# A change to a kernel

A Trainium2 kernel in Tile for eight cores. Each change is traced through the code before it is run; then its result is given, and at the end why.

## The inputs

From the reference program:

~~~python
kernel_name = 'mk_perceiver_d1_seqx_r2_7343de'
~~~

The reference program's inputs, by name, type and shape, before any split over the cores:

~~~text
x: bfloat16 [16, 64, 512]
ctx_1024: bfloat16 [16, 1601, 512]
L0_xattn_Wq: bfloat16 [512, 512]
L0_xattn_bq: bfloat16 [512]
L0_xattn_Wkv: bfloat16 [512, 1024]
L0_xattn_bkv: bfloat16 [1024]
L0_xattn_Wout: bfloat16 [512, 512]
L0_xattn_bout: bfloat16 [512]
L0_attn_Wq: bfloat16 [512, 512]
L0_attn_Wk: bfloat16 [512, 512]
L0_attn_Wv: bfloat16 [512, 512]
L0_attn_Wo: bfloat16 [512, 512]
L0_ffn_w1: bfloat16 [8, 2048, 512]
L0_ffn_w2: bfloat16 [8, 512, 1024]
L0_ffn_router_w: bfloat16 [8, 512]
~~~

## The kernel

This version passes the check below.

~~~python
import concourse.bass as bass
from concourse import mybir
from concourse.masks import make_identity
BF = mybir.dt.bfloat16
F32 = mybir.dt.float32
AF = mybir.ActivationFunctionType
ALU = mybir.AluOpType
AX = mybir.AxisListType
GROUPS = [list(range(8))]
SCALE = 32 ** -0.5
LC = 1601
NJ = 13
def input_shard_spec():
    a = ("core_a", "core_b", "hbm")
    return {
        "x": (a, None, None),
        "ctx_1024": (a, None, None),
        "L0_ffn_w1": (a, None, None),
        "L0_ffn_w2": (a, None, None),
    }
class K:
    pass
def setup(tc, ins, k):
    nc = tc.nc
    w = k.w
    k.x16 = [w.tile([64, 512], BF, name=f"x16_{b}") for b in range(2)]
    for b in range(2):
        nc.scalar.dma_start(out=k.x16[b][:], in_=ins["x"][b])
    k.wkv = w.tile([128, 4, 512, 2], BF, name="wkv")
    nc.sync.dma_start(
        out=k.wkv[:].rearrange("p k c two -> p k (c two)"),
        in_=ins["L0_xattn_Wkv"].rearrange("(k p) c -> p k c", p=128),
    )
    k.wq = w.tile([128, 4, 512], BF, name="wq")
    nc.sync.dma_start(out=k.wq[:], in_=ins["L0_xattn_Wq"].rearrange("(k p) c -> p k c", p=128))
    k.ctxT = []
    for b in range(2):
        row = []
        for c in range(4):
            n = 512 if c < 3 else 80
            row.append(k.cx.tile([128, 4, n], BF, name=f"ctxT{b}_{c}"))
        k.ctxT.append(row)
    def load_ctx(b):
        for c in range(4):
            t0, n = (c * 512, 512) if c < 3 else (LC - 80, 80)
            nc.sync.dma_start_transpose(out=k.ctxT[b][c][:], in_=ins["ctx_1024"][b, t0 : t0 + n, :])
    k.bk = w.tile([128, 4, 2], BF, name="bk")
    nc.scalar.dma_start(out=k.bk[:], in_=ins["L0_xattn_bkv"].rearrange("(g p two) -> p g two", p=128, two=2))
    k.bq = w.tile([1, 512], BF, name="bq")
    nc.scalar.dma_start(out=k.bq[:], in_=ins["L0_xattn_bq"].rearrange("(o c) -> o c", o=1))
    k.bout = w.tile([1, 512], BF, name="bout")
    nc.scalar.dma_start(out=k.bout[:], in_=ins["L0_xattn_bout"].rearrange("(o c) -> o c", o=1))
    k.bkvrow = w.tile([1, 1024], BF, name="bkvrow")
    nc.scalar.dma_start(out=k.bkvrow[:], in_=ins["L0_xattn_bkv"].rearrange("(o c) -> o c", o=1))
    k.rw = w.tile([8, 512], BF, name="rw")
    nc.scalar.dma_start(out=k.rw[:], in_=ins["L0_ffn_router_w"][:, :])
    load_ctx(0)
    k.wo = w.tile([128, 2, 2, 512], BF, name="wout")
    wsrc = ins["L0_xattn_Wout"].rearrange("(g p hh d) c -> g hh p d c", g=2, p=4, hh=2, d=32)
    for g in range(2):
        for hh in range(2):
            for p in range(4):
                nc.scalar.dma_start(out=k.wo[32 * p : 32 * p + 32, g, hh, :], in_=wsrc[g, hh, p])
    load_ctx(1)
    k.lin = {}
    for nm in ("Wq", "Wk", "Wv", "Wo"):
        t = w.tile([128, 4, 512], BF, name="lin" + nm)
        nc.sync.dma_start_transpose(out=t[:], in_=ins["L0_attn_" + nm][:, :])
        k.lin[nm] = t
    k.w1T = w.tile([128, 4, 2048], BF, name="w1T")
    for i in range(4):
        nc.sync.dma_start_transpose(
            out=k.w1T[:, :, i * 512 : (i + 1) * 512], in_=ins["L0_ffn_w1"][0, i * 512 : (i + 1) * 512, :]
        )
    k.w2T = w.tile([128, 8, 512], BF, name="w2T")
    nc.sync.dma_start_transpose(out=k.w2T[:], in_=ins["L0_ffn_w2"][0])
    k.ident = w.tile([128, 128], BF, name="ident")
    make_identity(nc, k.ident[:])
    k.id64 = w.tile([128, 64], BF, name="id64")
    nc.vector.tensor_add(k.id64[:], k.ident[:, 0:64], k.ident[:, 64:128])
    k.ones = w.tile([1, 128], BF, name="ones")
    nc.vector.memset(k.ones[:], 1.0)
    k.onecol = w.tile([128, 1], BF, name="onecol")
    nc.vector.memset(k.onecol[:], 1.0)
    k.hm = w.tile([128, 4], F32, name="hm")
    nc.vector.memset(k.hm[:], 0.0)
    for r in range(4):
        nc.vector.memset(k.hm[32 * r : 32 * r + 32, r : r + 1], 1.0)
    k.nhalf = w.tile([128, 1], F32, name="nhalf")
    nc.vector.memset(k.nhalf[:], -0.5)
    k.wv = w.tile([128, 4, 512], BF, name="wv")
    nc.gpsimd.tensor_copy(k.wv[:], k.wkv[:, :, :, 1])
    k.bk32 = w.tile([128, 4], F32, name="bk32")
    nc.vector.tensor_copy(k.bk32[:], k.bk[:, :, 0])
def layernorm(tc, k, src, out_bf, pool, tag):
    nc = tc.nc
    st = pool.tile([64, nc.vector.BN_STATS_DIM], F32, name="st_" + tag, tag="st")
    nc.vector.bn_stats(st[:], src)
    mv = pool.tile([64, nc.vector.BN_AGGR_DIM], F32, name="mv_" + tag, tag="mv")
    nc.vector.bn_aggr(mv[:], st[:])
    ve = pool.tile([64, 2], F32, name="ve_" + tag, tag="ve")
    nc.vector.tensor_scalar(ve[:, 0:1], mv[:, 1:2], 1e-5, None, op0=ALU.add)
    nc.gpsimd.tensor_tensor(ve[:, 1:2], ve[:, 0:1], k.nhalf[0:64, :], op=ALU.pow)
    nc.vector.tensor_scalar(out_bf, src, mv[:, 0:1], ve[:, 1:2], op0=ALU.subtract, op1=ALU.mult)
def transpose64(tc, k, src, dst, psum):
    nc = tc.nc
    tp = psum.tile([128, 4, 64], BF, name="tp", tag="c")
    for i in range(4):
        nc.tensor.transpose(tp[:, i, :], src[:, i * 128 : (i + 1) * 128], k.ident[0:64, 0:64])
    nc.vector.tensor_copy(dst, tp[:])
def queries(tc, k):
    nc = tc.nc
    k.xnT = k.w.tile([128, 4, 2, 64], BF, name="xn1T")
    for b in range(2):
        xn = k.t.tile([64, 512], BF, name="xn1", tag="xn")
        layernorm(tc, k, k.x16[b][:], xn[:], k.t, f"q{b}")
        transpose64(tc, k, xn, k.xnT[:, :, b, :], k.psM)
    k.QT = k.w.tile([128, 4, 2, 64], BF, name="QT")
    qp = k.psM.tile([128, 4, 128], F32, name="qp", tag="c")
    for g in range(4):
        for kt in range(4):
            nc.tensor.matmul(
                qp[:, g, :],
                lhsT=k.wq[:, kt, g * 128 : (g + 1) * 128],
                rhs=k.xnT[:, kt].rearrange("p b t -> p (b t)"),
                start=(kt == 0),
                stop=False,
            )
        nc.tensor.matmul(qp[:, g, :], lhsT=k.bq[:, g * 128 : (g + 1) * 128], rhs=k.ones[:], start=False, stop=True)
    nc.vector.tensor_copy(k.QT[:].rearrange("p g b t -> p g (b t)"), qp[:])
def residual_bias(tc, k):
    nc = tc.nc
    bvp = k.psM.tile([128, 4], F32, name="bvp", tag="c")
    bvperm = k.t.tile([1, 2, 2, 4, 32], BF, name="bvperm", tag="bvperm")
    nc.vector.tensor_copy(
        bvperm[:].rearrange("o g hh p d -> o g p hh d"),
        k.bkvrow[:].rearrange("o (g p hh d two) -> o g p hh d two", g=2, p=4, hh=2, two=2)[:, :, :, :, :, 1],
    ) if False else None
    src = k.bkvrow[:].rearrange("o (g p hh d two) -> o g p hh d two", g=2, p=4, hh=2, two=2)
    for g in range(2):
        for hh in range(2):
            nc.vector.tensor_copy(bvperm[:, g, hh], src[:, g, :, hh, :, 1])
    for g in range(2):
        for hh in range(2):
            i = g * 2 + hh
            nc.tensor.matmul(
                bvp[:, i : i + 1],
                lhsT=bvperm[:, g, hh].rearrange("o p d -> o (p d)"),
                rhs=k.ones[:, 0:1],
                start=True,
                stop=True,
            )
    bvc = k.w.tile([128, 4, 64], BF, name="bvc")
    nc.vector.tensor_copy(bvc[:], bvp[:].unsqueeze(2).to_broadcast([128, 4, 64]))
    rp = k.psM.tile([64, 512], F32, name="rp", tag="c")
    for i in range(4):
        nc.tensor.matmul(rp[:], lhsT=bvc[:, i, :], rhs=k.wo[:, i // 2, i % 2, :], start=(i == 0), stop=False)
    nc.tensor.matmul(rp[:], lhsT=k.ones[:, 0:64], rhs=k.bout[:], start=False, stop=True)
    k.xres = []
    for b in range(2):
        xr = k.w.tile([64, 512], F32, name=f"xres{b}")
        nc.vector.tensor_add(xr[:], rp[:], k.x16[b][:])
        k.xres.append(xr)
def attention(tc, k, b):
    nc = tc.nc
    KT, V = k.KT[b], k.V[b]
    O = k.psA.tile([128, 8, 33], F32, name=f"O{b}", tag="O")
    def kproj(c):
        src = k.ctxT[b][c]
        s0, n, t0 = (0, 512, c * 512) if c < 3 else (15, 65, 1536)
        for g in range(4):
            p = k.psM.tile([128, 512], F32, name="kp", tag="kv")
            for kt in range(4):
                nc.tensor.matmul(
                    p[:, 0:n],
                    lhsT=k.wkv[:, kt, g * 128 : (g + 1) * 128, 0],
                    rhs=src[:, kt, s0 : s0 + n],
                    start=(kt == 0),
                    stop=(kt == 3),
                )
            nc.vector.tensor_scalar(KT[:, g, t0 : t0 + n], p[:, 0:n], k.bk32[:, g : g + 1], None, op0=ALU.add)
    def vproj(jt):
        c = jt // 4
        s0, n = ((jt % 4) * 128, 128) if jt < 12 else (15, 65)
        src = k.ctxT[b][c]
        p = k.psM.tile([128, 512], F32, name="vp", tag="kv")
        for kt in range(4):
            nc.tensor.matmul(
                p[0:n, :], lhsT=src[:, kt, s0 : s0 + n], rhs=k.wv[:, kt, :], start=(kt == 0), stop=(kt == 3)
            )
        nc.vector.tensor_copy(V[0:n, jt, :, 0:32], p[0:n, :].rearrange("p (h d) -> p h d", d=32))
    def scores(u):
        jts = [2 * u, 2 * u + 1] if u < 6 else [12]
        n = 128 if u < 6 else 65
        m = len(jts)
        S = k.psA.tile([128, 4, 2, 4, 64], F32, name="S", tag="S")
        for ji, jt in enumerate(jts):
            for g in range(4):
                for r in range(4):
                    nc.tensor.matmul(
                        S[0:n, r, ji, g, :],
                        lhsT=KT[32 * r : 32 * r + 32, g, jt * 128 : jt * 128 + n],
                        rhs=k.QT[32 * r : 32 * r + 32, g, b, :],
                        start=True,
                        stop=True,
                    )
        P = k.pp.tile([128, 4, 2, 4, 64], BF, name="P", tag="P")
        nc.scalar.activation(P[0:n, :, 0:m], S[0:n, :, 0:m], AF.Exp, scale=SCALE)
        return P, jts, n
    def pv(P, jts, n):
        for ji, jt in enumerate(jts):
            for g in range(4):
                for r in range(4):
                    hh, p = r % 2, 2 * g + r // 2
                    nc.tensor.matmul(
                        O[64 * hh : 64 * hh + 64, p, :],
                        lhsT=P[0:n, r, ji, g, :],
                        rhs=V[0:n, jt, 4 * g + r, :],
                        start=(jt == 0 and g == 0 and r < 2),
                        stop=(jt == 12 and g == 3 and r >= 2),
                        skip_group_check=True,
                    )
    prev = None
    for c in range(4):
        kproj(c)
        for u in ((2 * c, 2 * c + 1) if c < 3 else (6,)):
            cur = scores(u)
            for jt in cur[1]:
                vproj(jt)
            if prev is not None:
                pv(*prev)
            prev = cur
    pv(*prev)
    ri = k.t.tile([128, 8], F32, name="ri", tag="ri")
    nc.vector.reciprocal(ri[:], O[:, :, 32])
    On = k.t.tile([128, 8, 32], BF, name="On", tag="On")
    nc.vector.tensor_tensor(On[:], O[:, :, 0:32], ri[:].unsqueeze(2).to_broadcast([128, 8, 32]), op=ALU.mult)
    return On
def featuremap(tc, k, src, dst, n, shape, tag):
    nc = tc.nc
    mn = k.t.tile(shape, F32, name="fm_mn" + tag, tag="fm_mn" + tag)
    nc.vector.tensor_scalar(mn[:], src, 0.0, None, op0=ALU.min)
    ex = k.t.tile(shape, F32, name="fm_ex" + tag, tag="fm_ex" + tag)
    nc.scalar.activation(ex[:], mn[:], AF.Exp)
    nc.vector.scalar_tensor_tensor(dst, src, 0.0, ex[:], op0=ALU.max, op1=ALU.add)
def chain(tc, k, b, On):
    nc = tc.nc
    ps = k.psM
    tp = ps.tile([128, 2, 128], BF, name="tpo", tag="c")
    for g in range(2):
        nc.tensor.transpose(tp[:, g, :], On[:, 4 * g : 4 * g + 4, :].rearrange("q p d -> q (p d)"), k.ident[:])
    OT = k.t.tile([128, 2, 128], BF, name="OT", tag="OT")
    nc.vector.tensor_copy(OT[:], tp[:])
    xp = ps.tile([64, 512], F32, name="xp", tag="c")
    for g in range(2):
        for hh in range(2):
            nc.tensor.matmul(
                xp[:],
                lhsT=OT[:, g, 64 * hh : 64 * hh + 64],
                rhs=k.wo[:, g, hh, :],
                start=(g == 0 and hh == 0),
                stop=(g == 1 and hh == 1),
            )
    x1 = k.t.tile([64, 512], F32, name="x1", tag="x1")
    nc.vector.tensor_add(x1[:], xp[:], k.xres[b][:])
    xn = k.t.tile([64, 512], BF, name="xn2", tag="xn")
    layernorm(tc, k, x1[:], xn[:], k.t, f"a{b}")
    xT = k.t.tile([128, 4, 64], BF, name="xn2T", tag="xnT")
    transpose64(tc, k, xn, xT[:], ps)
    kp = ps.tile([64, 512], F32, name="lkp", tag="kv")
    for kt in range(4):
        nc.tensor.matmul(kp[:], lhsT=xT[:, kt, :], rhs=k.lin["Wk"][:, kt, :], start=(kt == 0), stop=(kt == 3))
    kf = k.t.tile([64, 512], BF, name="kf", tag="kf")
    featuremap(tc, k, kp[:], kf[:], 64, [64, 512], "k")
    vp = ps.tile([64, 512], F32, name="lvp", tag="kv")
    for kt in range(4):
        nc.tensor.matmul(vp[:], lhsT=xT[:, kt, :], rhs=k.lin["Wv"][:, kt, :], start=(kt == 0), stop=(kt == 3))
    vb = k.t.tile([64, 512], BF, name="vb", tag="vb")
    nc.scalar.activation(vb[:], vp[:], AF.Copy)
    qp = ps.tile([128, 4, 64], F32, name="lqp", tag="c")
    for g in range(4):
        for kt in range(4):
            nc.tensor.matmul(
                qp[:, g, :],
                lhsT=k.lin["Wq"][:, kt, g * 128 : (g + 1) * 128],
                rhs=xT[:, kt, :],
                start=(kt == 0),
                stop=(kt == 3),
            )
    qf = k.t.tile([128, 4, 64], BF, name="qf", tag="qf")
    featuremap(tc, k, qp[:], qf[:], 128, [128, 4, 64], "q")
    kvp = ps.tile([128, 4, 4, 32], F32, name="kvp", tag="kv")
    ksp = ps.tile([128, 4], F32, name="ksp", tag="kv")
    for g in range(4):
        nc.tensor.matmul(
            kvp[:, g].rearrange("p h d -> p (h d)"),
            lhsT=kf[:, g * 128 : (g + 1) * 128],
            rhs=vb[:, g * 128 : (g + 1) * 128],
            start=True,
            stop=True,
        )
        nc.tensor.matmul(
            ksp[:, g : g + 1], lhsT=kf[:, g * 128 : (g + 1) * 128], rhs=k.onecol[0:64, :], start=True, stop=True
        )
    kvbd = k.t.tile([128, 4, 4, 32], BF, name="kvbd", tag="kvbd")
    hm = k.hm[:].unsqueeze(2).to_broadcast([128, 4, 32])
    for g in range(4):
        nc.vector.tensor_tensor(kvbd[:, g], kvp[:, g], hm, op=ALU.mult)
    ksbd = k.t.tile([128, 4, 4], BF, name="ksbd", tag="ksbd")
    nc.vector.tensor_tensor(
        ksbd[:],
        ksp[:].unsqueeze(2).to_broadcast([128, 4, 4]),
        k.hm[:].unsqueeze(1).to_broadcast([128, 4, 4]),
        op=ALU.mult,
    )
    npm = ps.tile([64, 512], F32, name="npm", tag="kv")
    dpm = ps.tile([64, 16], F32, name="dpm", tag="c")
    for g in range(4):
        nc.tensor.matmul(
            npm[:, g * 128 : (g + 1) * 128],
            lhsT=qf[:, g, :],
            rhs=kvbd[:, g].rearrange("p h d -> p (h d)"),
            start=True,
            stop=True,
        )
        nc.tensor.matmul(dpm[:, g * 4 : g * 4 + 4], lhsT=qf[:, g, :], rhs=ksbd[:, g, :], start=True, stop=True)
    rd = k.t.tile([64, 16], F32, name="rd", tag="rd")
    nc.vector.tensor_scalar(rd[:], dpm[:], 1e-6, None, op0=ALU.add)
    nc.vector.reciprocal(rd[:], rd[:])
    at = k.t.tile([64, 16, 32], BF, name="at", tag="at")
    nc.vector.tensor_tensor(
        at[:],
        npm[:].rearrange("p (h d) -> p h d", d=32),
        rd[:].unsqueeze(2).to_broadcast([64, 16, 32]),
        op=ALU.mult,
    )
    aT = k.t.tile([128, 4, 64], BF, name="aT", tag="xnT")
    transpose64(tc, k, at[:].rearrange("p h d -> p (h d)"), aT[:], ps)
    op = ps.tile([64, 512], F32, name="lop", tag="c")
    for kt in range(4):
        nc.tensor.matmul(op[:], lhsT=aT[:, kt, :], rhs=k.lin["Wo"][:, kt, :], start=(kt == 0), stop=(kt == 3))
    x2 = k.t.tile([64, 512], F32, name="x2", tag="x2")
    nc.vector.tensor_add(x2[:], op[:], x1[:])
    x2b = k.t.tile([64, 512], BF, name="x2b", tag="x2b")
    nc.gpsimd.tensor_copy(x2b[:], x2[:])
    x3 = k.t.tile([64, 512], BF, name="xn3", tag="xn")
    layernorm(tc, k, x2[:], x3[:], k.t, f"f{b}")
    pay = k.w.tile([128, 4, 64], BF, name=f"pay{b}")
    transpose64(tc, k, x3, pay[:], ps)
    xl = ps.tile([128, 256], F32, name="xl", tag="c")
    for hh in range(2):
        nc.tensor.matmul(
            xl[64 * hh : 64 * hh + 64, :],
            lhsT=k.ident[0:64, 0:64],
            rhs=x2b[:, hh * 256 : (hh + 1) * 256],
            start=True,
            stop=True,
        )
    k.x2l[b] = k.w.tile([128, 256], BF, name=f"x2l{b}")
    nc.vector.tensor_copy(k.x2l[b][:], xl[:])
    return pay
def allgather(tc, k, every, mine, pat):
    with tc.collective(replica_groups=GROUPS, shared_outs=[every], sems=1) as cc:
        (r,) = cc.sems
        inc = cc.remote_dma_broadcast_einops(every, mine, remote_sem=r, repeat=pat)
        cc.wait_inc(r, inc, acquire=[every])
def alltoall(tc, k, recv, send, pat):
    with tc.collective(replica_groups=GROUPS, shared_outs=[recv], sems=1) as cc:
        (r,) = cc.sems
        inc = cc.remote_dma_broadcast_einops(recv, send, remote_sem=r, rearrange=pat)
        cc.wait_inc(r, inc, acquire=[recv])
def router(tc, k, b, pay):
    nc = tc.nc
    gp = k.psM.tile([128, 8], F32, name="gp", tag="c")
    for hh in range(2):
        for kt in range(4):
            nc.tensor.matmul(
                gp[64 * hh : 64 * hh + 64, :],
                lhsT=pay[:, kt, :],
                rhs=k.rwT[:, kt, :],
                start=(kt == 0),
                stop=(kt == 3),
            )
    lg = k.t.tile([128, 8], F32, name="lg", tag="lg")
    nc.vector.tensor_copy(lg[:], gp[:])
    mx = k.t.tile([128, 8], F32, name="mx", tag="mx")
    nc.vector.max(mx[:], lg[:])
    sh = k.t.tile([128, 8], F32, name="sh", tag="sh")
    nc.vector.tensor_scalar(sh[:], lg[:], mx[:, 0:1], None, op0=ALU.subtract)
    ex = k.t.tile([128, 8], F32, name="rex", tag="rex")
    sm = k.t.tile([128, 1], F32, name="rsm", tag="rsm")
    nc.scalar.activation(ex[:], sh[:], AF.Exp, accum_out=sm[:])
    nc.vector.reciprocal(sm[:], sm[:])
    cb = k.t.tile([128, 8], F32, name="cb", tag="cb")
    nc.vector.scalar_tensor_tensor(cb[:], lg[:], mx[:, 1:2], ex[:], op0=ALU.is_ge, op1=ALU.mult)
    nc.vector.tensor_scalar(cb[:], cb[:], sm[:, 0:1], 0.5, op0=ALU.mult, op1=ALU.mult)
    D = k.w.tile([128, 8, 64], BF, name=f"D{b}")
    for e in range(8):
        nc.vector.tensor_scalar(D[:, e, :], k.id64[:], cb[:, e : e + 1], None, op0=ALU.mult)
    return D
def ffn(tc, k, b, every):
    nc = tc.nc
    y = k.fy.tile([128, 8, 512], BF, name="y", tag="y")
    for i in range(8):
        gp = k.psF.tile([128, 512], F32, name="gate", tag="g")
        up = k.psF.tile([128, 512], F32, name="up", tag="u")
        for dst, off in ((gp, 0), (up, 1024)):
            for kt in range(4):
                nc.tensor.matmul(
                    dst[:],
                    lhsT=k.w1T[:, kt, off + i * 128 : off + (i + 1) * 128],
                    rhs=every[:, :, kt, :],
                    start=(kt == 0),
                    stop=(kt == 3),
                )
        th = k.fy.tile([128, 512], BF, name="th", tag="th")
        nc.scalar.activation(th[:], gp[:], AF.Tanh, scale=0.5)
        sg = k.fy.tile([128, 512], F32, name="sg", tag="sg")
        nc.vector.scalar_tensor_tensor(sg[:], th[:], 1.0, gp[:], op0=ALU.add, op1=ALU.mult)
        nc.vector.tensor_tensor(y[:, i, :], sg[:], up[:], op=ALU.mult)
    send = k.fy.tile([128, 8, 256], BF, name="ysend", tag="ysend")
    for cp in range(4):
        o2 = k.psM.tile([128, 2, 256], F32, name="o2", tag="kv")
        for ci in range(2):
            c = cp * 2 + ci
            for kt in range(8):
                for hh in range(2):
                    nc.tensor.matmul(
                        o2[64 * hh : 64 * hh + 64, ci, :],
                        lhsT=y[:, kt, c * 64 : (c + 1) * 64],
                        rhs=k.w2T[:, kt, hh * 256 : (hh + 1) * 256],
                        start=(ci == 0 and kt == 0),
                        stop=(ci == 1 and kt == 7),
                        skip_group_check=True,
                    )
        if cp % 2 == 0:
            nc.vector.tensor_copy(send[:, cp * 2 : cp * 2 + 2, :], o2[:])
        else:
            nc.scalar.activation(send[:, cp * 2 : cp * 2 + 2, :], o2[:], AF.Copy)
    return send
def finish(tc, k, b, recv, D, out):
    nc = tc.nc
    fp = k.psM.tile([128, 256], F32, name="fp", tag="c")
    for e in range(8):
        for hh in range(2):
            h0 = 64 * hh
            nc.tensor.matmul(
                fp[h0 : h0 + 64, :],
                lhsT=D[h0 : h0 + 64, e, :],
                rhs=recv[h0 : h0 + 64, e, :],
                start=(e == 0),
                stop=(e == 7),
            )
    fin = k.fy.tile([128, 256], BF, name="fin", tag="fin")
    nc.vector.tensor_add(fin[:], fp[:], k.x2l[b][:])
    fe = k.fy.tile([128, 8, 256], BF, name="fe", tag="fe")
    allgather(tc, k, fe[:], fin[:], "R p f -> S p R f")
    ov = out.rearrange("(R b) t (hh f) -> b hh t R f", b=2, hh=2)
    for hh in range(2):
        eng = nc.sync if hh == 0 else nc.scalar
        eng.dma_start(out=ov[b, hh], in_=fe[64 * hh : 64 * hh + 64])
def kernel(tc, ins, outs):
    nc = tc.nc
    out = outs[0]
    k = K()
    with (
        tc.sbuf_pool(name="w", bufs=1) as w,
        tc.sbuf_pool(name="t", bufs=1) as t,
        tc.psum_pool(name="psM", bufs=1) as psM0,
    ):
        k.w, k.t = w, t
        class PS:
            def tile(self, shape, dt, name, tag):
                return psM0.tile(shape, dt, name=name, tag=tag, bufs=2 if tag == "kv" else 1)
        k.psM = PS()
        k.x2l = [None, None]
        every, D = [], []
        with (
            tc.sbuf_pool(name="cx", bufs=1) as cx,
            tc.psum_pool(name="psA", bufs=1) as psA,
            tc.sbuf_pool(name="pp", bufs=2) as pp,
        ):
            k.cx, k.psA, k.pp = cx, psA, pp
            setup(tc, ins, k)
            rp = k.psM.tile([128, 4, 8], BF, name="rwp", tag="c")
            for kt in range(4):
                nc.tensor.transpose(rp[:, kt, :], k.rw[:, kt * 128 : (kt + 1) * 128], k.ident[0:8, 0:8])
            k.rwT = w.tile([128, 4, 8], BF, name="rwT")
            nc.vector.tensor_copy(k.rwT[:], rp[:])
            queries(tc, k)
            residual_bias(tc, k)
            k.KT = [w.tile([128, 4, LC], BF, name=f"KT{b}") for b in range(2)]
            k.V = [w.tile([128, NJ, 16, 33], BF, name=f"V{b}") for b in range(2)]
            for b in range(2):
                nc.gpsimd.memset(k.V[b][:, :, :, 32], 1.0)
            for b in range(2):
                On = attention(tc, k, b)
                pay = chain(tc, k, b, On)
                ev = w.tile([128, 8, 4, 64], BF, name=f"every{b}")
                allgather(
                    tc, k, ev[:].rearrange("p R k t -> p R (k t)"), pay[:].rearrange("p k t -> p (k t)"), "R p f -> S p R f"
                )
                every.append(ev)
                D.append(router(tc, k, b, pay))
        with tc.psum_pool(name="psF", bufs=2) as psF, tc.sbuf_pool(name="fy", bufs=2) as fy:
            k.psF, k.fy = psF, fy
            for b in range(2):
                send = ffn(tc, k, b, every[b])
                recv = fy.tile([128, 8, 256], BF, name="yrecv", tag="yrecv")
                alltoall(tc, k, recv[:], send[:], "R p S f -> S p R f")
                finish(tc, k, b, recv, D[b], out)
~~~

## The check

Each version is built for the chip and then run in the instruction-level simulator with its race detector on. The run must end, and the outputs must be finite and agree with the reference within bounds. A version can fail by a data race, a semaphore race, a deadlock, NaN or inf, wrong values, a read of memory that it has not written, or a refusal by the build. The simulator fills memory that was never written with NaN and refuses most reads of bytes that still belong to an earlier tile. Tile gives a tile its slot at its first write; tiles of one tag take their slots in the order in which the code first writes them, while other ready work may be reordered; a deadlock over slots is found when the kernel is built.

## Change 1, to the kernel above

~~~diff
--- before.py
+++ after.py
@@ -1,6 +1,7 @@
+import ml_dtypes
+import numpy as np
 import concourse.bass as bass
 from concourse import mybir
-from concourse.masks import make_identity
 BF = mybir.dt.bfloat16
 F32 = mybir.dt.float32
 AF = mybir.ActivationFunctionType
@@ -10,6 +11,9 @@
 SCALE = 32 ** -0.5
 LC = 1601
 NJ = 13
+CAP = 256
+I16 = mybir.dt.int16
+I32 = mybir.dt.int32
 def input_shard_spec():
     a = ("core_a", "core_b", "hbm")
     return {
@@ -20,19 +24,29 @@
     }
 class K:
     pass
+def constants():
+    p = np.arange(128)
+    cols = {}
+    cols["ident"] = np.eye(128)
+    cols["id64"] = (p[:, None] % 64 == np.arange(64)[None, :]) * 1.0
+    cols["hm"] = (p[:, None] // 32 == np.arange(4)[None, :]) * 1.0
+    cols["tri"] = (p[:, None] < np.arange(128)[None, :] % 64) * 1.0
+    tok = np.zeros((128, 8, 2))
+    tok[:, :, 0] = p[:, None] % 64 + 1
+    tok[:, :, 1] = 64 * np.arange(8)[None, :]
+    cols["tok"] = tok.reshape(128, 16)
+    cols["ones"] = np.ones((128, 128))
+    where, off = {}, 0
+    for n, v in cols.items():
+        where[n] = (off, off + v.shape[1])
+        off += v.shape[1]
+    return np.concatenate(list(cols.values()), axis=1).astype(ml_dtypes.bfloat16), where
 def setup(tc, ins, k):
     nc = tc.nc
     w = k.w
-    k.x16 = [w.tile([64, 512], BF, name=f"x16_{b}") for b in range(2)]
-    for b in range(2):
-        nc.scalar.dma_start(out=k.x16[b][:], in_=ins["x"][b])
+    pid = nc.sync.partition_id()
     k.wkv = w.tile([128, 4, 512, 2], BF, name="wkv")
-    nc.sync.dma_start(
-        out=k.wkv[:].rearrange("p k c two -> p k (c two)"),
-        in_=ins["L0_xattn_Wkv"].rearrange("(k p) c -> p k c", p=128),
-    )
-    k.wq = w.tile([128, 4, 512], BF, name="wq")
-    nc.sync.dma_start(out=k.wq[:], in_=ins["L0_xattn_Wq"].rearrange("(k p) c -> p k c", p=128))
+    wkvs = ins["L0_xattn_Wkv"].rearrange("(k p) c -> p k c", p=128)
     k.ctxT = []
     for b in range(2):
         row = []
@@ -40,10 +54,30 @@
             n = 512 if c < 3 else 80
             row.append(k.cx.tile([128, 4, n], BF, name=f"ctxT{b}_{c}"))
         k.ctxT.append(row)
-    def load_ctx(b):
-        for c in range(4):
-            t0, n = (c * 512, 512) if c < 3 else (LC - 80, 80)
-            nc.sync.dma_start_transpose(out=k.ctxT[b][c][:], in_=ins["ctx_1024"][b, t0 : t0 + n, :])
+    def load_ctx(b, c):
+        t0, n = (c * 512, 512) if c < 3 else (LC - 80, 80)
+        nc.sync.dma_start_transpose(out=k.ctxT[b][c][:], in_=ins["ctx_1024"][b, t0 : t0 + n, :])
+    def load_wkv(g):
+        nc.sync.dma_start(
+            out=k.wkv[:, :, g * 128 : (g + 1) * 128, :].rearrange("p k c two -> p k (c two)"),
+            in_=wkvs[:, :, g * 256 : (g + 1) * 256],
+        )
+    load_wkv(0)
+    load_ctx(0, 0)
+    k.x16 = [w.tile([64, 512], BF, name=f"x16_{b}") for b in range(2)]
+    for b in range(2):
+        nc.scalar.dma_start(out=k.x16[b][:], in_=ins["x"][b])
+    for g in range(1, 4):
+        load_wkv(g)
+    table, where = constants()
+    cst_d = nc.inline_tensor(table, name="cst_table")
+    cst = w.tile([128, table.shape[1]], BF, name="cst")
+    nc.scalar.dma_start(out=cst[:], in_=cst_d[:, :])
+    def const(n):
+        return cst[:, where[n][0] : where[n][1]]
+    k.ident, k.id64, k.hm = const("ident"), const("id64"), const("hm")
+    k.tri, k.ones = const("tri"), const("ones")
+    k.tok = const("tok").rearrange("p (c two) -> p c two", two=2)
     k.bk = w.tile([128, 4, 2], BF, name="bk")
     nc.scalar.dma_start(out=k.bk[:], in_=ins["L0_xattn_bkv"].rearrange("(g p two) -> p g two", p=128, two=2))
     k.bq = w.tile([1, 512], BF, name="bq")
@@ -54,19 +88,28 @@
     nc.scalar.dma_start(out=k.bkvrow[:], in_=ins["L0_xattn_bkv"].rearrange("(o c) -> o c", o=1))
     k.rw = w.tile([8, 512], BF, name="rw")
     nc.scalar.dma_start(out=k.rw[:], in_=ins["L0_ffn_router_w"][:, :])
-    load_ctx(0)
+    k.wq = w.tile([128, 4, 512], BF, name="wq")
+    nc.sync.dma_start(out=k.wq[:], in_=ins["L0_xattn_Wq"].rearrange("(k p) c -> p k c", p=128))
+    eye_d = nc.inline_tensor(np.eye(8).astype(ml_dtypes.bfloat16), name="eye_table")
+    k.mine8 = w.tile([128, 8], BF, name="mine8")
+    nc.sync.dma_start(out=k.mine8[:], in_=eye_d[bass.ds(pid, 1), :].to_broadcast([128, 8]))
+    for c in range(1, 4):
+        load_ctx(0, c)
     k.wo = w.tile([128, 2, 2, 512], BF, name="wout")
     wsrc = ins["L0_xattn_Wout"].rearrange("(g p hh d) c -> g hh p d c", g=2, p=4, hh=2, d=32)
     for g in range(2):
         for hh in range(2):
             for p in range(4):
-                nc.scalar.dma_start(out=k.wo[32 * p : 32 * p + 32, g, hh, :], in_=wsrc[g, hh, p])
-    load_ctx(1)
+                nc.sync.dma_start(out=k.wo[32 * p : 32 * p + 32, g, hh, :], in_=wsrc[g, hh, p])
+    for c in range(2):
+        load_ctx(1, c)
     k.lin = {}
-    for nm in ("Wq", "Wk", "Wv", "Wo"):
+    for nm in ("Wk", "Wv", "Wq", "Wo"):
         t = w.tile([128, 4, 512], BF, name="lin" + nm)
         nc.sync.dma_start_transpose(out=t[:], in_=ins["L0_attn_" + nm][:, :])
         k.lin[nm] = t
+    for c in range(2, 4):
+        load_ctx(1, c)
     k.w1T = w.tile([128, 4, 2048], BF, name="w1T")
     for i in range(4):
         nc.sync.dma_start_transpose(
@@ -74,24 +117,17 @@
         )
     k.w2T = w.tile([128, 8, 512], BF, name="w2T")
     nc.sync.dma_start_transpose(out=k.w2T[:], in_=ins["L0_ffn_w2"][0])
-    k.ident = w.tile([128, 128], BF, name="ident")
-    make_identity(nc, k.ident[:])
-    k.id64 = w.tile([128, 64], BF, name="id64")
-    nc.vector.tensor_add(k.id64[:], k.ident[:, 0:64], k.ident[:, 64:128])
-    k.ones = w.tile([1, 128], BF, name="ones")
-    nc.vector.memset(k.ones[:], 1.0)
-    k.onecol = w.tile([128, 1], BF, name="onecol")
-    nc.vector.memset(k.onecol[:], 1.0)
-    k.hm = w.tile([128, 4], F32, name="hm")
-    nc.vector.memset(k.hm[:], 0.0)
-    for r in range(4):
-        nc.vector.memset(k.hm[32 * r : 32 * r + 32, r : r + 1], 1.0)
+    k.wv = w.tile([128, 4, 512], BF, name="wv")
+    for g in range(4):
+        nc.gpsimd.tensor_copy(k.wv[:, :, g * 128 : (g + 1) * 128], k.wkv[:, :, g * 128 : (g + 1) * 128, 1])
     k.nhalf = w.tile([128, 1], F32, name="nhalf")
-    nc.vector.memset(k.nhalf[:], -0.5)
-    k.wv = w.tile([128, 4, 512], BF, name="wv")
-    nc.gpsimd.tensor_copy(k.wv[:], k.wkv[:, :, :, 1])
+    nc.gpsimd.memset(k.nhalf[:], -0.5)
     k.bk32 = w.tile([128, 4], F32, name="bk32")
     nc.vector.tensor_copy(k.bk32[:], k.bk[:, :, 0])
+    for b in range(2):
+        nc.gpsimd.memset(k.V[b][:, :, :, 32], 1.0)
+    k.iota = w.tile([128, 513], I16, name="iota")
+    nc.gpsimd.iota(k.iota[:], pattern=[[1, 513]], base=0, channel_multiplier=0)
 def layernorm(tc, k, src, out_bf, pool, tag):
     nc = tc.nc
     st = pool.tile([64, nc.vector.BN_STATS_DIM], F32, name="st_" + tag, tag="st")
@@ -126,16 +162,12 @@
                 start=(kt == 0),
                 stop=False,
             )
-        nc.tensor.matmul(qp[:, g, :], lhsT=k.bq[:, g * 128 : (g + 1) * 128], rhs=k.ones[:], start=False, stop=True)
+        nc.tensor.matmul(qp[:, g, :], lhsT=k.bq[:, g * 128 : (g + 1) * 128], rhs=k.ones[0:1, :], start=False, stop=True)
     nc.vector.tensor_copy(k.QT[:].rearrange("p g b t -> p g (b t)"), qp[:])
 def residual_bias(tc, k):
     nc = tc.nc
     bvp = k.psM.tile([128, 4], F32, name="bvp", tag="c")
     bvperm = k.t.tile([1, 2, 2, 4, 32], BF, name="bvperm", tag="bvperm")
-    nc.vector.tensor_copy(
-        bvperm[:].rearrange("o g hh p d -> o g p hh d"),
-        k.bkvrow[:].rearrange("o (g p hh d two) -> o g p hh d two", g=2, p=4, hh=2, two=2)[:, :, :, :, :, 1],
-    ) if False else None
     src = k.bkvrow[:].rearrange("o (g p hh d two) -> o g p hh d two", g=2, p=4, hh=2, two=2)
     for g in range(2):
         for hh in range(2):
@@ -146,7 +178,7 @@
             nc.tensor.matmul(
                 bvp[:, i : i + 1],
                 lhsT=bvperm[:, g, hh].rearrange("o p d -> o (p d)"),
-                rhs=k.ones[:, 0:1],
+                rhs=k.ones[0:1, 0:1],
                 start=True,
                 stop=True,
             )
@@ -155,7 +187,7 @@
     rp = k.psM.tile([64, 512], F32, name="rp", tag="c")
     for i in range(4):
         nc.tensor.matmul(rp[:], lhsT=bvc[:, i, :], rhs=k.wo[:, i // 2, i % 2, :], start=(i == 0), stop=False)
-    nc.tensor.matmul(rp[:], lhsT=k.ones[:, 0:64], rhs=k.bout[:], start=False, stop=True)
+    nc.tensor.matmul(rp[:], lhsT=k.ones[0:1, 0:64], rhs=k.bout[:], start=False, stop=True)
     k.xres = []
     for b in range(2):
         xr = k.w.tile([64, 512], F32, name=f"xres{b}")
@@ -246,9 +278,10 @@
 def chain(tc, k, b, On):
     nc = tc.nc
     ps = k.psM
+    t2 = "c" if b == 0 else "kv"
     tp = ps.tile([128, 2, 128], BF, name="tpo", tag="c")
     for g in range(2):
-        nc.tensor.transpose(tp[:, g, :], On[:, 4 * g : 4 * g + 4, :].rearrange("q p d -> q (p d)"), k.ident[:])
+        nc.tensor.transpose(tp[:, g, :], On[:, 4 * g : 4 * g + 4, :].rearrange("q p d -> q (p d)"), k.ident)
     OT = k.t.tile([128, 2, 128], BF, name="OT", tag="OT")
     nc.vector.tensor_copy(OT[:], tp[:])
     xp = ps.tile([64, 512], F32, name="xp", tag="c")
@@ -267,12 +300,12 @@
     layernorm(tc, k, x1[:], xn[:], k.t, f"a{b}")
     xT = k.t.tile([128, 4, 64], BF, name="xn2T", tag="xnT")
     transpose64(tc, k, xn, xT[:], ps)
-    kp = ps.tile([64, 512], F32, name="lkp", tag="kv")
+    kp = ps.tile([64, 512], F32, name="lkp", tag=t2)
     for kt in range(4):
         nc.tensor.matmul(kp[:], lhsT=xT[:, kt, :], rhs=k.lin["Wk"][:, kt, :], start=(kt == 0), stop=(kt == 3))
     kf = k.t.tile([64, 512], BF, name="kf", tag="kf")
     featuremap(tc, k, kp[:], kf[:], 64, [64, 512], "k")
-    vp = ps.tile([64, 512], F32, name="lvp", tag="kv")
+    vp = ps.tile([64, 512], F32, name="lvp", tag=t2)
     for kt in range(4):
         nc.tensor.matmul(vp[:], lhsT=xT[:, kt, :], rhs=k.lin["Wv"][:, kt, :], start=(kt == 0), stop=(kt == 3))
     vb = k.t.tile([64, 512], BF, name="vb", tag="vb")
@@ -289,8 +322,8 @@
             )
     qf = k.t.tile([128, 4, 64], BF, name="qf", tag="qf")
     featuremap(tc, k, qp[:], qf[:], 128, [128, 4, 64], "q")
-    kvp = ps.tile([128, 4, 4, 32], F32, name="kvp", tag="kv")
-    ksp = ps.tile([128, 4], F32, name="ksp", tag="kv")
+    kvp = ps.tile([128, 4, 4, 32], F32, name="kvp", tag=t2)
+    ksp = ps.tile([128, 4], F32, name="ksp", tag=t2)
     for g in range(4):
         nc.tensor.matmul(
             kvp[:, g].rearrange("p h d -> p (h d)"),
@@ -300,20 +333,20 @@
             stop=True,
         )
         nc.tensor.matmul(
-            ksp[:, g : g + 1], lhsT=kf[:, g * 128 : (g + 1) * 128], rhs=k.onecol[0:64, :], start=True, stop=True
+            ksp[:, g : g + 1], lhsT=kf[:, g * 128 : (g + 1) * 128], rhs=k.ones[0:64, 0:1], start=True, stop=True
         )
     kvbd = k.t.tile([128, 4, 4, 32], BF, name="kvbd", tag="kvbd")
-    hm = k.hm[:].unsqueeze(2).to_broadcast([128, 4, 32])
+    hm = k.hm.unsqueeze(2).to_broadcast([128, 4, 32])
     for g in range(4):
         nc.vector.tensor_tensor(kvbd[:, g], kvp[:, g], hm, op=ALU.mult)
     ksbd = k.t.tile([128, 4, 4], BF, name="ksbd", tag="ksbd")
     nc.vector.tensor_tensor(
         ksbd[:],
         ksp[:].unsqueeze(2).to_broadcast([128, 4, 4]),
-        k.hm[:].unsqueeze(1).to_broadcast([128, 4, 4]),
+        k.hm.unsqueeze(1).to_broadcast([128, 4, 4]),
         op=ALU.mult,
     )
-    npm = ps.tile([64, 512], F32, name="npm", tag="kv")
+    npm = ps.tile([64, 512], F32, name="npm", tag=t2)
     dpm = ps.tile([64, 16], F32, name="dpm", tag="c")
     for g in range(4):
         nc.tensor.matmul(
@@ -345,20 +378,26 @@
     nc.gpsimd.tensor_copy(x2b[:], x2[:])
     x3 = k.t.tile([64, 512], BF, name="xn3", tag="xn")
     layernorm(tc, k, x2[:], x3[:], k.t, f"f{b}")
-    pay = k.w.tile([128, 4, 64], BF, name=f"pay{b}")
-    transpose64(tc, k, x3, pay[:], ps)
-    xl = ps.tile([128, 256], F32, name="xl", tag="c")
-    for hh in range(2):
-        nc.tensor.matmul(
-            xl[64 * hh : 64 * hh + 64, :],
-            lhsT=k.ident[0:64, 0:64],
-            rhs=x2b[:, hh * 256 : (hh + 1) * 256],
-            start=True,
-            stop=True,
-        )
-    k.x2l[b] = k.w.tile([128, 256], BF, name=f"x2l{b}")
-    nc.vector.tensor_copy(k.x2l[b][:], xl[:])
-    return pay
+    x3T = k.t.tile([128, 4, 64], BF, name="xn3T", tag="xnT")
+    transpose64(tc, k, x3, x3T[:], ps)
+    pay = k.w.tile([128, 264], BF, name=f"pay{b}")
+    sel, ex, sm = router(tc, k, x3T, pay[:, 256:264])
+    for dst, src in ((pay[:, 0:256], x3), (None, x2b)):
+        xl = ps.tile([128, 256], F32, name="xl", tag="c")
+        for hh in range(2):
+            nc.tensor.matmul(
+                xl[64 * hh : 64 * hh + 64, :],
+                lhsT=k.ident[0:64, 0:64],
+                rhs=src[:, hh * 256 : (hh + 1) * 256],
+                start=True,
+                stop=True,
+            )
+        if dst is None:
+            k.x2l[b] = k.w.tile([128, 256], BF, name=f"x2l{b}")
+            nc.vector.tensor_copy(k.x2l[b][:], xl[:])
+        else:
+            nc.vector.tensor_copy(dst, xl[:])
+    return pay, (sel, ex, sm)
 def allgather(tc, k, every, mine, pat):
     with tc.collective(replica_groups=GROUPS, shared_outs=[every], sems=1) as cc:
         (r,) = cc.sems
@@ -369,14 +408,14 @@
         (r,) = cc.sems
         inc = cc.remote_dma_broadcast_einops(recv, send, remote_sem=r, rearrange=pat)
         cc.wait_inc(r, inc, acquire=[recv])
-def router(tc, k, b, pay):
+def router(tc, k, xT, sel):
     nc = tc.nc
     gp = k.psM.tile([128, 8], F32, name="gp", tag="c")
     for hh in range(2):
         for kt in range(4):
             nc.tensor.matmul(
                 gp[64 * hh : 64 * hh + 64, :],
-                lhsT=pay[:, kt, :],
+                lhsT=xT[:, kt, :],
                 rhs=k.rwT[:, kt, :],
                 start=(kt == 0),
                 stop=(kt == 3),
@@ -385,58 +424,146 @@
     nc.vector.tensor_copy(lg[:], gp[:])
     mx = k.t.tile([128, 8], F32, name="mx", tag="mx")
     nc.vector.max(mx[:], lg[:])
+    nc.vector.tensor_scalar(sel, lg[:], mx[:, 1:2], None, op0=ALU.is_ge)
     sh = k.t.tile([128, 8], F32, name="sh", tag="sh")
     nc.vector.tensor_scalar(sh[:], lg[:], mx[:, 0:1], None, op0=ALU.subtract)
     ex = k.t.tile([128, 8], F32, name="rex", tag="rex")
     sm = k.t.tile([128, 1], F32, name="rsm", tag="rsm")
     nc.scalar.activation(ex[:], sh[:], AF.Exp, accum_out=sm[:])
+    return sel, ex, sm
+def combine_weights(tc, k, b, route):
+    nc = tc.nc
+    sel, ex, sm = route
     nc.vector.reciprocal(sm[:], sm[:])
     cb = k.t.tile([128, 8], F32, name="cb", tag="cb")
-    nc.vector.scalar_tensor_tensor(cb[:], lg[:], mx[:, 1:2], ex[:], op0=ALU.is_ge, op1=ALU.mult)
+    nc.vector.tensor_tensor(cb[:], sel, ex[:], op=ALU.mult)
     nc.vector.tensor_scalar(cb[:], cb[:], sm[:, 0:1], 0.5, op0=ALU.mult, op1=ALU.mult)
     D = k.w.tile([128, 8, 64], BF, name=f"D{b}")
     for e in range(8):
-        nc.vector.tensor_scalar(D[:, e, :], k.id64[:], cb[:, e : e + 1], None, op0=ALU.mult)
+        nc.gpsimd.tensor_scalar(D[:, e, :], k.id64, cb[:, e : e + 1], None, op0=ALU.mult)
     return D
-def ffn(tc, k, b, every):
-    nc = tc.nc
-    y = k.fy.tile([128, 8, 512], BF, name="y", tag="y")
+def positions(tc, k, b, ev):
+    nc = tc.nc
+    f = k.f1
+    tmp = f.tile([128, 8, 8], BF, name="seltmp", tag="seltmp")
+    nc.vector.tensor_tensor(
+        tmp[:], ev[:, :, 256:264], k.mine8[:].unsqueeze(1).to_broadcast([128, 8, 8]), op=ALU.mult
+    )
+    mn = f.tile([128, 8], F32, name="mine", tag="mine")
+    nc.vector.tensor_reduce(mn[:], tmp[:], axis=AX.X, op=ALU.add)
+    mb = f.tile([128, 2, 8], BF, name="mineb", tag="mineb")
+    nc.vector.tensor_copy(mb[:, 0, :], mn[:])
+    inc = f.tile([128, 8], F32, name="minc", tag="minc")
+    nc.vector.tensor_tensor_scan(inc[:], k.ones[:, 0:8], mn[:], 0.0, op0=ALU.mult, op1=ALU.add)
+    nc.vector.tensor_tensor(mb[:, 1, :], inc[:], mn[:], op=ALU.subtract)
+    pp = k.psM.tile([128, 16], F32, name="posp", tag="c")
+    nc.tensor.matmul(pp[:, 0:8], lhsT=k.tri[0:64, :], rhs=mb[0:64, 0, :], start=True, stop=False)
+    nc.tensor.matmul(pp[:, 0:8], lhsT=k.ones[0:64, :], rhs=mb[0:64, 1, :], start=False, stop=True)
+    for j in range(2):
+        nc.tensor.matmul(pp[:, 8:16], lhsT=k.ones[0:64, :], rhs=mb[0:64, j, :], start=(j == 0), stop=(j == 1))
+    pos = f.tile([128, 8], F32, name="pos", tag="pos")
+    nc.vector.scalar_tensor_tensor(pos[:], mn[:], 4096.0, pp[:, 0:8], op0=ALU.mult, op1=ALU.add)
+    nc.vector.tensor_scalar(pos[:], pos[:], -4096.0, None, op0=ALU.add)
+    cnt = f.tile([1, 1], I32, name="cnt", tag="cnt")
+    nc.vector.tensor_copy(cnt[:], pp[0:1, 15:16])
+    return pos, cnt
+def expert(tc, k, b, ev, pos, s0):
+    nc = tc.nc
+    f = k.f2
+    oh = f.tile([128, 8, CAP], BF, name="oh", tag="oh")
+    for c in range(8):
+        nc.vector.tensor_scalar(
+            oh[:, c, :], k.iota[:, s0 : s0 + CAP], pos[:, c : c + 1], None, op0=ALU.is_equal
+        )
+    xs = k.f2.tile([128, 2, 2, CAP], BF, name="xs", tag="xs")
+    gx = [k.psF.tile([128, 2, CAP], F32, name=f"gx{dh}", tag="gu"[dh]) for dh in range(2)]
+    for dt in range(2):
+        for c in range(8):
+            for dh in range(2):
+                h0 = 64 * dh
+                nc.tensor.matmul(
+                    gx[dh][:, dt, :],
+                    lhsT=ev[h0 : h0 + 64, c, dt * 128 : (dt + 1) * 128],
+                    rhs=oh[h0 : h0 + 64, c, :],
+                    start=(c == 0),
+                    stop=(c == 7),
+                )
+    nc.vector.tensor_copy(xs[:, 0], gx[0][:])
+    nc.scalar.activation(xs[:, 1], gx[1][:], AF.Copy)
+    ns = CAP // 128
+    tp = k.psM.tile([128, ns, 2], F32, name="tokp", tag="c")
+    for st in range(ns):
+        for c in range(8):
+            nc.tensor.matmul(
+                tp[:, st, :],
+                lhsT=oh[0:64, c, st * 128 : (st + 1) * 128],
+                rhs=k.tok[0:64, c, :],
+                start=(c == 0),
+                stop=(c == 7),
+            )
+    tk = f.tile([128, ns], F32, name="tk", tag="tk")
+    nc.vector.tensor_reduce(tk[:], tp[:], axis=AX.X, op=ALU.add)
+    oht = f.tile([128, ns, 512], BF, name="oht", tag="oht")
+    for st in range(ns):
+        nc.vector.tensor_scalar(oht[:, st, :], k.iota[:, 1:513], tk[:, st : st + 1], None, op0=ALU.is_equal)
+    y = f.tile([128, 8, CAP], BF, name="y", tag="y")
     for i in range(8):
-        gp = k.psF.tile([128, 512], F32, name="gate", tag="g")
-        up = k.psF.tile([128, 512], F32, name="up", tag="u")
+        gp = k.psF.tile([128, CAP], F32, name="gate", tag="g")
+        up = k.psF.tile([128, CAP], F32, name="up", tag="u")
         for dst, off in ((gp, 0), (up, 1024)):
             for kt in range(4):
                 nc.tensor.matmul(
                     dst[:],
                     lhsT=k.w1T[:, kt, off + i * 128 : off + (i + 1) * 128],
-                    rhs=every[:, :, kt, :],
+                    rhs=xs[:, kt // 2, kt % 2, :],
                     start=(kt == 0),
                     stop=(kt == 3),
                 )
-        th = k.fy.tile([128, 512], BF, name="th", tag="th")
+        th = f.tile([128, CAP], BF, name="th", tag="th")
         nc.scalar.activation(th[:], gp[:], AF.Tanh, scale=0.5)
-        sg = k.fy.tile([128, 512], F32, name="sg", tag="sg")
+        sg = f.tile([128, CAP], F32, name="sg", tag="sg")
         nc.vector.scalar_tensor_tensor(sg[:], th[:], 1.0, gp[:], op0=ALU.add, op1=ALU.mult)
         nc.vector.tensor_tensor(y[:, i, :], sg[:], up[:], op=ALU.mult)
-    send = k.fy.tile([128, 8, 256], BF, name="ysend", tag="ysend")
+    yo = f.tile([128, ns, 512], BF, name="yo", tag="yo")
+    for st in range(ns):
+        o2 = k.psM.tile([128, 512], F32, name="o2", tag="kv")
+        for kt in range(8):
+            nc.tensor.matmul(
+                o2[:],
+                lhsT=y[:, kt, st * 128 : (st + 1) * 128],
+                rhs=k.w2T[:, kt, :],
+                start=(kt == 0),
+                stop=(kt == 7),
+            )
+        nc.vector.tensor_copy(yo[:, st, :], o2[:])
     for cp in range(4):
-        o2 = k.psM.tile([128, 2, 256], F32, name="o2", tag="kv")
+        z = k.psM.tile([128, 2, 256], F32, name="z", tag="kv")
         for ci in range(2):
             c = cp * 2 + ci
-            for kt in range(8):
+            for st in range(ns):
                 for hh in range(2):
                     nc.tensor.matmul(
-                        o2[64 * hh : 64 * hh + 64, ci, :],
-                        lhsT=y[:, kt, c * 64 : (c + 1) * 64],
-                        rhs=k.w2T[:, kt, hh * 256 : (hh + 1) * 256],
-                        start=(ci == 0 and kt == 0),
-                        stop=(ci == 1 and kt == 7),
-                        skip_group_check=True,
+                        z[64 * hh : 64 * hh + 64, ci, :],
+                        lhsT=oht[:, st, c * 64 : (c + 1) * 64],
+                        rhs=yo[:, st, hh * 256 : (hh + 1) * 256],
+                        start=(st == 0),
+                        stop=(st == ns - 1),
                     )
+        yield cp, z
+def ffn(tc, k, b, ev, pos, cnt):
+    nc = tc.nc
+    send = k.fy.tile([128, 8, 256], BF, name="ysend", tag="ysend")
+    for cp, z in expert(tc, k, b, ev, pos, 0):
         if cp % 2 == 0:
-            nc.vector.tensor_copy(send[:, cp * 2 : cp * 2 + 2, :], o2[:])
+            nc.vector.tensor_copy(send[:, cp * 2 : cp * 2 + 2, :], z[:])
         else:
-            nc.scalar.activation(send[:, cp * 2 : cp * 2 + 2, :], o2[:], AF.Copy)
+            nc.scalar.activation(send[:, cp * 2 : cp * 2 + 2, :], z[:], AF.Copy)
+    n = nc.values_load(cnt[0:1, 0:1], min_val=0, max_val=512)
+    with tc.If(n > CAP):
+        for cp, z in expert(tc, k, b, ev, pos, CAP):
+            nc.vector.tensor_tensor(
+                send[:, cp * 2 : cp * 2 + 2, :], z[:], send[:, cp * 2 : cp * 2 + 2, :], op=ALU.add
+            )
     return send
 def finish(tc, k, b, recv, D, out):
     nc = tc.nc
@@ -474,7 +601,9 @@
                 return psM0.tile(shape, dt, name=name, tag=tag, bufs=2 if tag == "kv" else 1)
         k.psM = PS()
         k.x2l = [None, None]
-        every, D = [], []
+        k.KT = [w.tile([128, 4, LC], BF, name=f"KT{b}") for b in range(2)]
+        k.V = [w.tile([128, NJ, 16, 33], BF, name=f"V{b}") for b in range(2)]
+        evs, routes = [], []
         with (
             tc.sbuf_pool(name="cx", bufs=1) as cx,
             tc.psum_pool(name="psA", bufs=1) as psA,
@@ -489,23 +618,22 @@
             nc.vector.tensor_copy(k.rwT[:], rp[:])
             queries(tc, k)
             residual_bias(tc, k)
-            k.KT = [w.tile([128, 4, LC], BF, name=f"KT{b}") for b in range(2)]
-            k.V = [w.tile([128, NJ, 16, 33], BF, name=f"V{b}") for b in range(2)]
-            for b in range(2):
-                nc.gpsimd.memset(k.V[b][:, :, :, 32], 1.0)
             for b in range(2):
                 On = attention(tc, k, b)
-                pay = chain(tc, k, b, On)
-                ev = w.tile([128, 8, 4, 64], BF, name=f"every{b}")
-                allgather(
-                    tc, k, ev[:].rearrange("p R k t -> p R (k t)"), pay[:].rearrange("p k t -> p (k t)"), "R p f -> S p R f"
-                )
-                every.append(ev)
-                D.append(router(tc, k, b, pay))
-        with tc.psum_pool(name="psF", bufs=2) as psF, tc.sbuf_pool(name="fy", bufs=2) as fy:
-            k.psF, k.fy = psF, fy
+                pay, route = chain(tc, k, b, On)
+                ev = w.tile([128, 8, 264], BF, name=f"ev{b}")
+                allgather(tc, k, ev[:], pay[:], "R p f -> S p R f")
+                evs.append(ev)
+                routes.append(combine_weights(tc, k, b, route))
+        with (
+            tc.psum_pool(name="psF", bufs=2) as psF,
+            tc.sbuf_pool(name="fy", bufs=2) as fy,
+            tc.sbuf_pool(name="f1", bufs=2) as f1,
+        ):
+            k.psF, k.fy, k.f1, k.f2 = psF, fy, f1, fy
+            pc = [positions(tc, k, b, evs[b]) for b in range(2)]
             for b in range(2):
-                send = ffn(tc, k, b, every[b])
+                send = ffn(tc, k, b, evs[b], *pc[b])
                 recv = fy.tile([128, 8, 256], BF, name="yrecv", tag="yrecv")
                 alltoall(tc, k, recv[:], send[:], "R p S f -> S p R f")
-                finish(tc, k, b, recv, D[b], out)
+                finish(tc, k, b, recv, routes[b], out)
~~~

### Trace

1. The hunks in order, without judgement.
 - Header and `constants()`: a bf16 table `cst` replaces `ident`, `id64`, `ones`, `onecol` and `hm`.
 - `setup`: loads are reordered, and `mine8`, `iota` and the early `V` ones are new.
 - `queries`, `residual_bias`: `k.ones` is now sliced to one row.
 - `chain`: `lkp`, `lvp`, `kvp`, `ksp`, `npm` move to tag `t2`. The router moves before the gather, and `pay` becomes [128, 264].
 - `router`/`combine_weights`: split; `D` is built on GpSimd.
 - `positions`, `expert`, `ffn`: tokens are packed into 256 slots, with a second pass under `tc.If`.
 - `kernel`: `KT` and `V` are created earlier; pool `f1` is new, and `f2` is `fy`.

2. Table columns: `ident` 0:128, `id64` 128:192, `hm` 192:196, `tri` 196:324, `tok` 324:340, `ones` 340:468. One DMA writes all 468 columns before any reader. The values 0, 1, 1..64 and multiples of 64 up to 448 are exact in bf16. `k.ident`, `k.hm` and `k.id64` are now access patterns, and their uses drop `[:]` accordingly. `k.ones[0:64, 0:1]` supplies what `onecol` supplied.

3. Loads: does any context column or weight go missing? `load_wkv` runs for g = 0 and then 1..3, covering raw columns 0:1024. Context 0 is loaded for c = 0 and 1..3, context 1 for 0..1 and 2..3. All transposes stay on `nc.sync`, so there is one transposing stream. `k.V` is created before `setup`, so its memset of column 32 has a tile. This closes.

4. Payload: is every byte of `pay` written before `allgather`? The router writes columns 256:264 through `sel`; the first pass of the `xl` loop writes 0:256. Both matmul halves write rows 0:64 and 64:128. The two `xl` tiles share tag "c", but each is copied before the next needs the slot.

5. Positions: `tri` gives the count of earlier selected tokens within a chunk. The scan minus `mn` gives the counts of earlier chunks. A selected token gets mn·4096 + pp − 4096 = pp; an unselected one is negative and matches no iota value. Column 15 holds the total count. The group on `pp[:, 0:8]` closes before the one on `8:16` starts, so the latter's clearing of `has_written` bits, which the Trainium skill's PSUM page says leaves data, harms nothing.

6. Expert indices: `gx[dh][:, dt, :]` holds features dh·256 + dt·128 onward, and kt = 0, 1, 3 reads `xs[:, 0, 0]`, `xs[:, 0, 1]`, `xs[:, 1, 1]`, as W1 expects. The last token has tk = 64 + 448 = 512, matching `iota` column 512, which exists. An empty slot has tk = 0, and `iota[:, 1:513]` starts at 1. With s0 = 256 the slice ends at 512. In `z`, the ci = 0 groups stop before ci = 1 starts in the same quadrants.

7. PSUM tags in `chain`. The pool wrapper gives `bufs=2 if tag == "kv" else 1`, so "c" has one slot. For b = 0, `t2 = "c" if b == 0 else "kv"` gives "c".
 - `lkp`: its readers are the two vector operations of `featuremap`, which finish without another "c" tile. It releases, then `lvp` is read by the copy into `vb`, then `lqp` is read into `qf`. These are serial and close.

8. `kvp` and `ksp` both use "c" for b = 0. Does that lock? At g = 0 `kvp` takes the slot, and `ksp` must wait for its release. The `kvp` matmuls for g = 1..3 need only `kf` and `vb`, so they are ready work that may go ahead of the blocked `ksp`. The four `kvbd` multiplies read `kvp` and `k.hm`, not `ksp`. So `kvp` can release, `ksp` can follow, and `ksbd` can release it. A build that permits that reordering escapes here.

9. `npm` and `dpm`: `npm = ps.tile(..., tag=t2)` is "c" for b = 0, and `dpm = ps.tile([64, 16], F32, name="dpm", tag="c")` is also "c". The first write at g = 0 is to `npm`, which takes the only slot. The matmuls into `npm` for g = 1..3 can run. The last reader of `npm` is `at`, through `nc.vector.tensor_tensor(at[:], npm..., rd...)`. That operation needs `rd`, which comes from `nc.vector.tensor_scalar(rd[:], dpm[:], 1e-6, ...)`. `dpm` needs the slot that `npm` holds.
 - The cycle is `npm` release → `at` → `rd` → `dpm` write → `npm` release. Could reordering put `dpm` first? Tiles of one tag are first written in code order, and `npm` at g = 0 precedes `dpm`. Even the reverse order would let `dpm` release, but that order is not available.
 - In the earlier code `npm` used "kv" and `dpm` used "c", so the two coexisted. For b = 1 that still holds. The cycle is in b = 0, on every schedule.

10. SBUF in the last phase, padded to 32 bytes: `w` is about 143200, `t` about 19872, `fy` is 28704 × 2 = 57408, and `f1` is 576. The sum is 221056 bytes. The SBUF page of the Trainium skill gives about 208 KiB usable, 212992 bytes, so this is 8064 over. The old kernel sums to about 209536 and fits. This is a second fault, but its tiles are first written long after `dpm` of b = 0; the printed lines do not show whether the build totals pools before it schedules.

11. Banks: attention uses three in `psM`, one for `O` and four for `S`, eight in all; the later phase uses 3 + 4 = 7. No bank excess.

12. Weighing: the packing arithmetic holds. The single "c" slot asked to hold `npm` and `dpm` together is certain from the code and is met in the first `chain`. The space excess would be a refusal, later in program order. The forecast is a slot deadlock found at build.

Verdict before the run: it deadlocks (chance of passing: 3 in 100).

### Result

The version was refused by the build.

~~~text
ValueError: Not enough space for pool "fy" with 56.0625 kb per partition, max_allocated=0 in MemoryType.SB. There was 48.59375 kb per partition left
Pool allocated at kernel.py:704
~~~

## Trying a fix

Step 10 names the refusal: `fy` asks 57408 bytes (56.0625 kb) against 49760 left (48.59375 kb), with `f1` still to come; `expert` tiles need one buffer. Step 9's `npm`/`dpm` cycle lies behind it, so `dpm`, and step 8's `ksp`, go to "kv".

~~~diff
--- before.py
+++ after.py
@@ -324,5 +324,5 @@
     featuremap(tc, k, qp[:], qf[:], 128, [128, 4, 64], "q")
     kvp = ps.tile([128, 4, 4, 32], F32, name="kvp", tag=t2)
-    ksp = ps.tile([128, 4], F32, name="ksp", tag=t2)
+    ksp = ps.tile([128, 4], F32, name="ksp", tag="kv")
     for g in range(4):
         nc.tensor.matmul(
@@ -348,5 +348,5 @@
     )
     npm = ps.tile([64, 512], F32, name="npm", tag=t2)
-    dpm = ps.tile([64, 16], F32, name="dpm", tag="c")
+    dpm = ps.tile([64, 16], F32, name="dpm", tag="kv")
     for g in range(4):
         nc.tensor.matmul(
@@ -630,6 +630,7 @@
             tc.sbuf_pool(name="fy", bufs=2) as fy,
             tc.sbuf_pool(name="f1", bufs=2) as f1,
+            tc.sbuf_pool(name="f2", bufs=1) as f2,
         ):
-            k.psF, k.fy, k.f1, k.f2 = psF, fy, f1, fy
+            k.psF, k.fy, k.f1, k.f2 = psF, fy, f1, f2
             pc = [positions(tc, k, b, evs[b]) for b in range(2)]
             for b in range(2):
~~~

The double-buffered tiles of `fy` fall to 12800 × 2 = 25600 bytes; `f1` takes 576 and `f2` 15904, together 42080 of 49760. `npm` and `dpm` now coexist for both batches, since "kv" has two slots. Single slots make `expert` serial, across the `tc.If` as well, but no reader there waits for a later tile of its own tag. The conditional second pass and the remote payload remain unrun, which is the main risk. Chance of passing: 82 in 100.

The patched version passed the check.

The pass confirms that the pools now fit and that the build finds no slot cycle; the patched version was not run on a chip. The patch cures the shortage. No run tested the moves of `ksp` and `dpm` alone. "`expert` tiles need one buffer" is too wide: `th` and `sg`, 1536 bytes more, could keep two. "serial" overstates too: only tiles of one tag exclude each other, so that overlap is given up. The two slots of "kv" let `npm` and `dpm` coexist for b = 1; for b = 0 they coexist because their tags differ.

## Why change 1 failed

A pool's slots, each tag's bytes times its `bufs`, must fit in the room that the open pools leave. The message gives this rule; the padding and the count are Tile's. Before the change `fy` held 24064 × 2 = 48128 bytes, and `npm` and `dpm` had separate tags. By the slot rule, a tile whose release needs a later tile of the same one-slot tag never frees it.

On a chip. The build refuses this version, so no program exists and nothing reaches a chip.

The trace in hindsight. Step 10 found the cause, with the right `fy` total; the ranking and the forecast of a deadlock in step 12 failed. Step 12 called the shortage "later in program order", although step 10 had noted that the printed lines do not show whether pools are totalled before scheduling. The message charges the whole pool, with `max_allocated=0`, and no slot deadlock was reported. Likely the space check comes first. An excess fixed by `bufs` and shapes holds on every schedule, so step 12 had no ground to place it second.

Step 10's excess of 8064 includes `f1`; for `fy` alone its figures give 7488, against the message's 7648. The remaining 160 bytes are unexplained by the printed lines.

The slot cycle of step 9 follows from the code, but no run showed it: the first build stopped at the pool, and the patched version already keeps `npm` and `dpm` under different tags for b = 0. Whether step 8's `ksp` had to move stays open as well.

To carry over. When a change moves many new tiles into a pool with `bufs=2`, add up every tag in bytes times its slots against the room the open pools leave, and do not rank that excess behind a scheduling fault merely because its tiles are written later.
